# A change to a kernel

A Trainium2 kernel in raw Bass. Each change is traced through the code before it is run; then its result is given, and at the end why.

## The kernel

This version passes the check below. Parts that the changes do not touch are left out, as marked.

~~~python
import math
from contextlib import ExitStack
import concourse.bass as bass
import numpy as np
from concourse import mybir
FP32 = mybir.dt.float32
BF16 = mybir.dt.bfloat16
INT32 = mybir.dt.int32
ALU = mybir.AluOpType
ACT = mybir.ActivationFunctionType
AX = mybir.AxisListType
P = 128
SLOTS = 2
HEAD_START = 8
EPS = 1e-5
SHRINK = 0.01
MODES_AT_ONCE = 4
ROUND = 1.5 * 2.0 ** 23
def done(n):
    return n + 1 + HEAD_START
def stored_to(n):
    return 16 * (n + 1)
class Steps:
    def __init__(self, eng, sem):
        self.eng, self.sem, self.base, self.n = eng, sem, 0, 0
    def at(self, base):
        self.base, self.n = base, 0
    def __call__(self, ins):
        ins.then_inc(self.sem, 1)
        self.n += 1
        self.eng.wait_ge(self.sem, self.base + self.n)
def turns(eng, stages, items, unroll=SLOTS):
    most = max(lag for _, lag in stages)
    def turn(k, start):
        for stage, lag in stages:
            if not isinstance(k, int) or 0 <= k - lag < items:
                stage(k - lag, (start - lag) % unroll)
    rounds = (items - most) // unroll
    for k in range(most):
        turn(k, k)
    if rounds > 0:
        with eng.Fori(0, rounds) as i:
            for w in range(unroll):
                turn(i * unroll + most + w, most + w)
    for k in range(most + max(rounds, 0) * unroll, items + most):
# ... lines 46 to 58 stand in the diff
    B, T, D, M = dims["B"], dims["T"], dims["D"], dims["M"]
    TH, H2, F = T // P, D // P, 2 * M
    with ExitStack() as ctx:
        s = Scope(nc, ctx, "emb")
        ids = s.sb("ids", [P, B * TH], INT32)
        ident = s.sb("ident", [P, P])
        dft = s.sb("dft", [P, TH, 3 * M])
        pos = s.sb("pos", [P, TH, D])
        angle = s.sb("angle", [P, TH, D])
        turns = s.sb("turns", [P, TH, D])
        cosp = s.sb("cosp", [P, TH, D])
        sinp = s.sb("sinp", [P, TH, D])
# ... lines 71 to 80 left out
        p_rows = [s.ps(f"p_rows{i}", [P, 512]) for i in range(SLOTS)]
        p_x = [s.ps(f"p_x{i}", [P, 512]) for i in range(SLOTS)]
        p_modes = [s.ps(f"p_modes{i}", [P, 512]) for i in range(SLOTS)]
        loaded = s.sem("loaded")
        ones_set = s.sem("ones_set")
        v_step, a_step = s.sem("v_step"), s.sem("a_step")
# ... lines 87 to 91 left out
        gathered = s.sems("gathered")
# ... lines 93 to 95 left out
        products = s.sem("products")
# ... lines 97 to 99 left out
        stored = s.sems("stored")
        with nc.Block() as block:
            @block.sync
            def _(sp):
                sp.dma_start(ids[:], d["ids"]).then_inc(loaded, 16)
                sp.dma_start(ident[:], d["ident"]).then_inc(loaded, 16)
# ... lines 106 to 111 left out
                for h in range(2):
                    part = slice(h * M, (h + 1) * M)
                    sp.dma_start(col[part, 0:1], d["mode_weights"].rearrange("(n a) -> n a", a=1)).then_inc(loaded, 16)
                    sp.dma_start(col[part, 1:2], d["phase"].rearrange("(n a) -> n a", a=1)).then_inc(loaded, 16)
                for slot in range(SLOTS):
                    sp.sem_inc(stored[slot], 16)
# ... lines 118 to 125 left out
            def _(pool):
                nc.gpsimd.memset(rows_t[F:F + 1], 1.0).then_inc(ones_set, 1)
                pool.wait_ge(loaded, 12 * 16)
                pool.wait_ge(ones_set, 1)
                with pool.Fori(0, B // SLOTS) as i:
                    for slot in range(SLOTS):
                        b = i * SLOTS + slot
                        pool.wait_ge(rows_turned, done(b - SLOTS))
                        nc.gpsimd.tensor_copy(id_slot[:, slot], ids[:, bass.ds(b * TH, TH)]).then_inc(ids_copied, 1)
                        pool.wait_ge(ids_copied, b + 1)
                        pool.sem_inc(gather_gate, 1)
                        for c in range(TH):
                            pool.indirect_dma_start(rows[:, slot, c], None, d["table"],
                                                    bass.IndirectOffsetOnAxis(id_slot[:, slot, c:c + 1], axis=0))\
                                .then_inc(gathered[slot], 16)
            @block.vector
            def _(dve):
                step = Steps(dve, v_step)
# ... lines 144 to 189 left out
            def _(act):
# ... lines 191 to 211 left out
            def _(pe):
# ... lines 213 to 241 left out
def mix_modes(nc, d, dims, modes_sb, mixed_sb):
    B, D, M = dims["B"], dims["D"], dims["M"]
    H2, G = D // P, MODES_AT_ONCE
    NG, WS = M // G, 4
# ... lines 246 to 250 left out
        loaded = s.sems("loaded", WS)
# ... lines 252 to 256 left out
            def _(sp):
                for n in range(WS):
                    sp.dma_start(w[:, n], d["afno"][n]).then_inc(loaded[n], 16)
                with sp.Fori(1, H2 * NG // WS) as i:
                    for slot in range(WS):
                        n = i * WS + slot
                        sp.wait_ge(mixed, n - WS + 1)
                        sp.dma_start(w[:, slot], d["afno"][bass.ds(n, 1)].rearrange("a p g r n -> p (a g) r n"))\
                            .then_inc(loaded[slot], 16)
            @block.tensor
            def _(pe):
                for h in range(H2):
                    with pe.Fori(0, NG // WS) as i:
                        for slot in range(WS):
                            n = h * NG + i * WS + slot
                            pe.wait_ge(loaded[slot], 16 * (h * (NG // WS) + i + 1))
                            pe.wait_ge(shrunk, done(n - SLOTS))
                            for g in range(G):
                                out = p_mix[slot % SLOTS][:, g * 2 * B:(g + 1) * 2 * B]
                                for part in range(2):
                                    first = (i * WS + slot) * (G * 3) + g * 3 + 1 - part
                                    parts = modes_sb[:, h, bass.ds(first, 2), :].rearrange("p c b -> p (c b)")
                                    last = nc.tensor.matmul(out, w[:, slot, g, part, :], parts,
                                                            start=(part == 0), stop=(part == 1))
                            last.then_inc(mixed, 1)
# ... lines 282 to 298 left out
def layers(nc, d, dims, mixed_sb):
    B, T, D, M, H = dims["B"], dims["T"], dims["D"], dims["M"], dims["H"]
    NH, TB = dims["NH"], dims["TB"]
    H2, NP, HK = D // P, B // 2, H // P
    NT = 2 * T // P
    W = 2 * T
    KC = dims["KC"]
    NQ = 3 * H2
    USES = NQ + H2 + 1
    with ExitStack() as ctx:
        s = Scope(nc, ctx, "lay")
        ident = s.sb("ident", [P, P])
# ... lines 311 to 335 left out
        ab = s.sb("ab", [2 * NH, W])
# ... lines 337 to 345 left out
        loaded, set_up = s.sem("loaded"), s.sem("set_up")
        res_loaded = s.sems("res_loaded")
        mix_copied, mix_turned, mix_t_ready = s.sem("mix_copied"), s.sem("mix_turned"), s.sem("mix_t_ready")
        inverted, x2_ready = s.sem("inverted"), s.sem("x2_ready")
# ... lines 350 to 354 left out
        normed = [s.sem(f"normed{n}") for n in range(3)]
# ... lines 356 to 365 left out
        v_gate, p_gate = s.sem("v_gate"), s.sem("p_gate")
        n_loads = 10
        with nc.Block() as block:
# ... lines 369 to 436 left out
                def front(i, slot):
                    norm_scales(0, i)
                    pool.wait_ge(x3_scaled, done(i))
                    nc.gpsimd.tensor_tensor(x3[:, slot], x3[:, slot], row(1), ALU.add).then_inc(x3_ready, 1)
                    pool.wait_ge(x3_ready, done(i))
                    pool.wait_ge(x4_ready, done(i - SLOTS))
                    nc.gpsimd.tensor_tensor(x3b[:, slot], x3[:, slot], row(2), ALU.add).then_inc(x3b_ready, 1)
# ... lines 444 to 450 left out
            def _(dve):
# ... lines 452 to 472 left out
                def front(i, slot):
                    dve.wait_ge(inverted, done(i))
                    dve.wait_ge(x3_scaled, done(i - 1))
                    dve.wait_ge(res_loaded[slot], (i - slot) * (16 // SLOTS) + 16)
                    dve.wait_ge(normed[0], done(i - 1))
                    for bb in range(2):
                        last = nc.vector.tensor_tensor(x2[:, bb * NT // 2:(bb + 1) * NT // 2],
                                                       p_inv[bb][:, :].rearrange("p (c n) -> p c n", n=D),
                                                       res[:, slot, bb * NT // 2:(bb + 1) * NT // 2], ALU.add)
                    last.then_inc(x2_ready, 1)
                    dve.wait_ge(x2_ready, done(i))
                    norm_stats(0, i, x2)
# ... lines 485 to 489 left out
                def convolve(i, slot):
                    for n in range(NQ):
                        u = i * NQ + n
                        kind, hf = n // H2, n % H2
# ... lines 494 to 496 left out
                        for k in range(KC):
                            tap = KC - 1 - k
                            w = cols[:, b_conv + n * KC + tap:b_conv + n * KC + tap + 1]
                            src = pre[:, n, :, tap:tap + T]
# ... lines 501 to 528 left out
            def _(act):
# ... lines 530 to 532 left out
                def normalise(n, i, out, src):
                    q = norms[n]
                    act.wait_ge(shift_ready[n], done(i))
                    for j in range(NT):
                        last = nc.scalar.activation(out[:, j], src[:, j], ACT.Identity, bias=q["shift"][:, j:j + 1],
                                                    scale=q["rstd"][:, j:j + 1])
                    last.then_inc(normed[n], 1)
                def front(i, slot):
                    act.wait_ge(x2_ready, done(i - SLOTS))
                    act.dma_start(res[:, slot].rearrange("p (b c) n -> p b c n", b=2),
                                  d["residual"][bass.ds(i * 2, 2)].rearrange("b p c n -> p b c n")).then_inc(res_loaded[slot], 16)
                    act.wait_ge(mix_turned, done(i))
                    act.wait_ge(inverted, done(i - 1))
                    nc.scalar.activation(mix_t[:], p_h[0][:, 0:D], ACT.Copy).then_inc(mix_t_ready, 1)
# ... lines 547 to 592 left out
            def _(pe):
                for sm in (mix_turned, inverted, x3_turned, up_done, down_done, xn_turned, proj_done):
                    pe.sem_inc(sm, HEAD_START)
# ... lines 596 to 608 left out
                def inverse(i, slot):
# ... lines 610 to 613 left out
                    for bb in range(2):
                        part = slice(bb * 2 * M, (bb + 1) * 2 * M)
# ... lines 616 to 618 left out
                    last.then_inc(inverted, 1)
# ... lines 620 to 628 left out
                def turn_xn(i, slot):
                    pe.wait_ge(normed[2], done(i))
                    for hf in range(H2):
                        for j in range(NT):
                            last = nc.tensor.transpose(p_t[hf][:, j * P:(j + 1) * P], xn[:, slot, j, hf * P:(hf + 1) * P], ident[:])
# ... lines 634 to 646 left out
                def summed(i, slot):
                    pe.wait_ge(x4_ready, done(i))
                def project(i, uses):
                    pe.wait_ge(xnt_ready, done(i))
                    for n in uses:
                        if n >= 4:
                            pe.wait_ge(pre_ready, done(i * NQ + n - 4))
                        for c in range(H2):
                            if n < NQ:
                                lhs = wp[:, n // H2, c, (n % H2) * P:(n % H2 + 1) * P]
                            elif n == NQ:
# ... lines 658 to 660 left out
                            out = p_proj[n % 4][:, :] if n != NQ else p_proj[n % 4][0:2 * NH, :]
                            last = nc.tensor.matmul(out, lhs, xnt[:, c], start=(c == 0), stop=(c == H2 - 1))
                        last.then_inc(proj_done, 1)
                def project_first(i, slot):
                    project(i, range(2))
                def project_rest(i, slot):
                    project(i, range(2, USES))
                turns(pe, [(turn_modes, 0), (turn_x3, 1), (inverse, 0), (mlp_up, 1), (turn_xn, 2), (mlp_down, 1),
                           (drained, 0), (project_first, 2), (summed, 1), (project_rest, 2)], NP)
def delta_scan(nc, d, dims):
    B, T, NH, TB, D = dims["B"], dims["T"], dims["NH"], dims["TB"], dims["D"]
# ... lines 672 to 702 stand in the diff
        u_ready = [s.sem(f"u_ready{x}") for x in range(2)]
# ... lines 704 to 757 stand in the diff
                for part in range(2):
                    sp.dma_start(d["scales"][part].rearrange("(g b) h -> (b h) g", g=G), scales[:, part], allow_slow_non_contiguous=True).then_inc(scales_stored, 16)
                sp.wait_ge(scales_stored, 32)
                for slot in range(SLOTS):
# ... lines 762 to 916 stand in the diff
    QMAX = 127.0
    with ExitStack() as ctx:
        s = Scope(nc, ctx, "fin")
        ident = s.sb("ident", [P, P])
        identb = s.sb("identb", [P, P], BF16)
        spread = s.sb("spread", [NH, H2, P])
        sc = s.sb("sc", [NH, 2, B])
        gn = s.sb("gn", [P, 2, H2])
        gsc = s.sb("gsc", [P, 2, H2, B])
        wo = s.sb("wo", [P, H2, D])
        rows = s.sb("rows", [P, 2, D])
# ... lines 928 to 947 left out
        st = {k: s.sb(k, sh) for k, sh in (("stats", [P, NT, 6]), ("mv", [P, NT, 2]), ("vare", [P, NT]), ("nmean", [P, NT]),
                                           ("rstd", [P, NT]), ("rq", [P, NT]), ("shift", [P, NT]))}
        p_g = s.ps("p_g", [P, 512])
        p_o = [s.ps(f"p_o{i}", [P, 512]) for i in range(2)]
        p_f = [s.ps(f"p_f{i}", [P, 512]) for i in range(2)]
        p_t = [s.ps(f"p_t{i}", [P, 512], BF16) for i in range(2)]
        loaded, v_step, parts_ready, gsc_ready, spread_done = (s.sem("loaded"), s.sem("v_step"), s.sem("parts_ready"),
                                                               s.sem("gsc_ready"), s.sem("spread_done"))
        in_loaded = s.sems("in_loaded")
# ... lines 957 to 962 left out
        out_stored = s.sems("out_stored")
        v_gate, p_gate, a_gate, t_gate = s.sem("v_gate"), s.sem("p_gate"), s.sem("a_gate"), s.sem("t_gate")
        n_loads = 9
        def turns(eng, attn, quant):
            attn(0, 0)
            with eng.Fori(0, (NP - 2) // SLOTS) as k:
                for w in range(SLOTS):
                    attn(k * SLOTS + 1 + w, (1 + w) % SLOTS)
                    quant(k * SLOTS + w, w)
            attn(NP - 1, 1)
            quant(NP - 2, 0)
            quant(NP - 1, 1)
        with nc.Block() as block:
            @block.sync
            def _(sp):
                for slot in range(SLOTS):
                    sp.sem_inc(out_stored[slot], 16)
                sp.dma_start(ident[:], d["ident"]).then_inc(loaded, 16)
# ... lines 981 to 988 left out
                def attn(i, slot):
                    sp.wait_ge(gated, done(i - SLOTS))
                    sp.wait_ge(h2_ready, done(i - SLOTS))
                    for hf in range(H2):
                        for bb in range(2):
                            src = d["o"][:, bass.ds(i * 2 + bb, 1), hf * P:(hf + 1) * P, :].rearrange("k a p t -> p (k a) t")
                            sp.dma_start(o[:, slot, hf, bb].rearrange("p (k t) -> p k t", t=TB), src).then_inc(in_loaded[slot], 16)
                    sp.dma_start(gate[:, slot], d["gate"][bass.ds(i, 1)].rearrange("a p c t -> p (a c) t")).then_inc(in_loaded[slot], 16)
# ... lines 997 to 1010 left out
            def _(pool):
# ... lines 1012 to 1031 left out
            def _(dve):
                for sm in (gated, h2_ready, stats_done, mv_ready, xq_ready, xqt_v, out_ready):
                    dve.sem_inc(sm, HEAD_START)
                step = Steps(dve, v_step)
# ... lines 1036 to 1098 left out
            def _(act):
# ... lines 1100 to 1159 left out
def layout(inputs):
    x = np.asarray(inputs["x"])
    B, T = x.shape
    tok = {k[len("L0_tok_"):]: np.asarray(v) for k, v in inputs.items() if k.startswith("L0_tok_")}
    V, M = tok["freq_real_w"].shape
# ... lines 1165 to 1169 left out
    turn = 2 * np.pi * ((t * m) % T) / T
# ... lines 1171 to 1174 left out
    for part, w in enumerate((tok["afno_wr"], tok["afno_wi"])):
# ... lines 1176 to 1178 left out
    G = MODES_AT_ONCE
# ... lines 1180 to 1195 left out
    NH, KC = attn["Wa"].shape[1], attn["q_conv"].shape[1]
# ... lines 1197 to 1222 left out
    return out, dict(B=B, T=T, D=D, M=M, V=V, H=H, NH=NH, KC=KC, TB=32)
def scratch_shapes(dims):
    B, T, D, NH, TB = (dims[k] for k in ("B", "T", "D", "NH", "TB"))
# ... lines 1226 to 1234 left out
def program(nc, d, dims):
    B, D, M = dims["B"], dims["D"], dims["M"]
# ... lines 1237 to 1242 left out
            modes_sb = Scope(nc, inner, "first").sb("modes", [P, D // P, 3 * M, B])
# ... lines 1244 to 1259 left out
~~~

## The check

Each version is built for the chip and then run in the instruction-level simulator with its race detector on. The run must end, and the outputs must be finite and agree with the reference within bounds. A version can fail by a data race, a semaphore race, a deadlock, NaN or inf, wrong values, a read of memory that it has not written, or a refusal by the build. The simulator fills memory that was never written with NaN and refuses most reads of bytes that still belong to an earlier tile.

## Change 1, to the kernel above

~~~diff
--- before.py
+++ after.py
@@ -46,13 +46,19 @@
         turn(k, k)
 class Scope:
     def __init__(self, nc, ctx, tag):
-        self.nc, self.ctx, self.tag = nc, ctx, tag
+        self.nc, self.ctx, self.tag, self.held = nc, ctx, tag, []
+        ctx.callback(self.clear)
+    def clear(self):
+        if self.held:
+            self.nc.clear_and_free_semaphores(self.held)
+            self.nc.all_engine_barrier()
     def sb(self, name, shape, dt=FP32):
         return self.ctx.enter_context(self.nc.sbuf_tensor(f"{self.tag}_{name}", shape, dt))
     def ps(self, name, shape, dt=FP32):
         return self.ctx.enter_context(self.nc.psum_tensor(f"{self.tag}_{name}", shape, dt))
     def sem(self, name):
-        return self.ctx.enter_context(self.nc.semaphore(f"{self.tag}_{name}"))
+        self.held.append(self.nc.alloc_semaphore(f"{self.tag}_{name}"))
+        return self.held[-1]
     def sems(self, name, n=SLOTS):
         return [self.sem(f"{name}{i}") for i in range(n)]
 def embed_and_transform(nc, d, dims, modes_sb):
@@ -672,31 +678,42 @@
     DH = D // NH
     G, NTB = B * NH // P, T // TB
     GC = G // 2
+    SEG = TB // G
+    PAIRS = TB // 2
+    assert SEG == 4 and NTB % SLOTS == 0
     with ExitStack() as ctx:
         s = Scope(nc, ctx, "scan")
+        ident = s.sb("ident", [P, P])
         qkv = s.sb("qkv", [P, SLOTS, 3, G, DH, TB])
         o = s.sb("o", [P, SLOTS, G, DH, TB])
-        sq = s.sb("sq", [P, G, DH, TB])
-        ab = s.sb("ab", [P, 2, G, T])
+        alpha = s.sb("alpha", [P, G, T])
+        beta = s.sb("beta", [P, SLOTS, G, TB])
         half = s.sb("half", [P, G])
-        norm = s.sb("norm", [P, SLOTS, 2, G, TB])
-        inv = s.sb("inv", [P, SLOTS, 2, G, TB])
-        vfac = s.sb("vfac", [P, SLOTS, G, TB])
+        squares_sum = s.sb("squares_sum", [P, 2, TB])
+        root = s.sb("root", [P, 2, TB])
+        norm = s.sb("norm", [P, 2, TB])
+        inv = s.sb("inv", [P, SLOTS, G, 2, TB])
+        vfac = s.sb("vfac", [P, TB])
+        c_k = s.sb("c_k", [P, TB])
         c = s.sb("c", [P, SLOTS, G, TB])
         S = [s.sb(f"S{x}", [P, GC, DH, DH]) for x in range(2)]
         Sk = [s.sb(f"Sk{x}", [P, GC, DH, DH]) for x in range(2)]
         uk = [s.sb(f"uk{x}", [P, GC, DH, DH]) for x in range(2)]
-        Sq = [s.sb(f"Sq{x}", [P, GC, DH, DH]) for x in range(2)]
+        Sq = s.sb("Sq", [P, SLOTS, 2, G, DH, DH])
         r = [s.sb(f"r{x}", [P, GC, DH]) for x in range(2)]
         cr = [s.sb(f"cr{x}", [P, GC, DH]) for x in range(2)]
         u = [s.sb(f"u{x}", [P, GC, DH]) for x in range(2)]
         sums = s.sb("sums", [P, 2, G, NTB])
         tot = s.sb("tot", [P, 6, G])
         scales = s.sb("scales", [P, 2, G])
+        p_o = [s.ps(f"p_o{i}", [P, 512]) for i in range(SLOTS)]
+        p_square = s.ps("p_square", [P, 2, DH * TB])
+        p_unused = [s.ps(f"p_unused{i}", [P, DH * TB]) for i in range(2)]
         loaded, set_up = s.sem("loaded"), s.sem("set_up")
-        tile_loaded = s.sems("tile_loaded")
-        squared, summed, rooted, v_step, c_ready, v_ready = (s.sem("squared"), s.sem("summed"), s.sem("rooted"),
-                                                             s.sem("v_step"), s.sem("c_ready"), s.sem("v_ready"))
+        first_loaded, rest_loaded = s.sems("first_loaded"), s.sems("rest_loaded")
+        squared, squares_summed, rooted, normed, inverted, v_scaled = (
+            s.sem("squared"), s.sem("squares_summed"), s.sem("rooted"), s.sem("normed"), s.sem("inverted"), s.sem("v_scaled"))
+        vfac_ready, c_k_ready, c_ready = s.sem("vfac_ready"), s.sem("c_k_ready"), s.sem("c_ready")
         prod = [s.sem(f"prod{x}") for x in range(2)]
         red = [s.sem(f"red{x}") for x in range(2)]
         scaled = [s.sem(f"scaled{x}") for x in range(2)]
@@ -704,54 +721,64 @@
         uk_ready = [s.sem(f"uk_ready{x}") for x in range(2)]
         decayed = [s.sem(f"decayed{x}") for x in range(2)]
         state = [s.sem(f"state{x}") for x in range(2)]
-        sq_ready = [s.sem(f"sq_ready{x}") for x in range(2)]
-        o_ready = [s.sem(f"o_ready{x}") for x in range(2)]
-        o_scaled, o_summed = s.sem("o_scaled"), s.sem("o_summed")
+        pool_by_q = [s.sem(f"pool_by_q{x}") for x in range(2)]
+        dve_by_q = [s.sem(f"dve_by_q{x}") for x in range(2)]
+        o_summed, o_ready, o_totalled = s.sem("o_summed"), s.sem("o_ready"), s.sem("o_totalled")
         o_stored = s.sems("o_stored")
-        a_gate = s.sem("a_gate")
-        t_step, scales_ready, scales_stored = s.sem("t_step"), s.sem("scales_ready"), s.sem("scales_stored")
+        a_gate, v_gate, e_gate = s.sem("a_gate"), s.sem("v_gate"), s.sem("e_gate")
+        var_ready, t_step, scales_ready, scales_stored = s.sem("var_ready"), s.sem("t_step"), s.sem("scales_ready"), s.sem("scales_stored")
         def groups(x):
             return slice(x * GC, (x + 1) * GC)
-        def over_d(ap):
-            return ap.rearrange("p g (a e) -> p g a e", a=1).broadcast_to([P, GC, DH, DH])
+        def over_d(ap, n=GC):
+            return ap.rearrange("p g (a e) -> p g a e", a=1).broadcast_to([P, n, DH, DH])
         def over_e(ap):
             return ap.rearrange("p g (d a) -> p g d a", a=1).broadcast_to([P, GC, DH, DH])
-        def vec(slot, kind, x, t):
-            return qkv[:, slot, kind, groups(x), :, bass.ds(t, 1)].rearrange("p g d a -> p g (d a)")
-        def turns(eng, prepare, scan, finish):
-            prepare(0, 0)
-            with eng.Fori(0, NTB // SLOTS - 1) as k:
+        def vec(slot, kind, gs, t):
+            return qkv[:, slot, kind, gs, :, bass.ds(t, 1)].rearrange("p g d a -> p g (d a)")
+        def last_step(tb, sg, st, slot):
+            if isinstance(sg, int) and sg * SEG + st == 0:
+                return tb * TB - 1, 1 - slot, TB - 1
+            return tb * TB + sg * SEG + st - 1, slot, sg * SEG + st - 1
+        def tiles(eng, segment):
+            def tile(tb, slot, before, after):
+                segment(tb, 0, slot, before, after)
+                with eng.Fori(1, G) as sg:
+                    segment(tb, sg, slot, True, after)
+            tile(0, 0, False, True)
+            with eng.Fori(0, (NTB - 2) // SLOTS) as k:
                 for w in range(SLOTS):
-                    scan(k * SLOTS + w, w)
-                    finish(k * SLOTS + w, w)
-                    prepare(k * SLOTS + w + 1, 1 - w)
-            scan(NTB - 2, 0)
-            finish(NTB - 2, 0)
-            prepare(NTB - 1, 1)
-            scan(NTB - 1, 1)
-            finish(NTB - 1, 1)
+                    tile(k * SLOTS + 1 + w, (1 + w) % SLOTS, True, True)
+            tile(NTB - 1, 1, True, False)
         with nc.Block() as block:
             @block.sync
             def _(sp):
                 for slot in range(SLOTS):
                     sp.sem_inc(o_stored[slot], 16)
-                for part in range(2):
-                    sp.dma_start(ab[:, part], d["ab"][part].rearrange("(g b) h t -> (b h) g t", g=G)).then_inc(loaded, 16)
+                sp.dma_start(alpha[:], d["ab"][0].rearrange("(g b) h t -> (b h) g t", g=G)).then_inc(loaded, 16)
                 sp.dma_start(half[:], d["half"][:, 0:G]).then_inc(loaded, 16)
+                sp.dma_start(ident[:], d["ident"]).then_inc(loaded, 16)
                 def load(tb, slot):
-                    for kind in range(3):
-                        src = d["qkv"][kind, bass.ds(tb, 1)].rearrange("a (g b) (h e) t -> (b h) (a g) (e t)", g=G, h=NH)
-                        sp.dma_start(qkv[:, slot, kind].rearrange("p g e t -> p g (e t)"), src).then_inc(tile_loaded[slot], 16)
+                    sp.dma_start(beta[:, slot], d["ab"][1].rearrange("(g b) h t -> (b h) g t", g=G)[:, :, bass.ds(tb * TB, TB)])\
+                        .then_inc(first_loaded[slot], 16)
+                    for gs, sm in ((slice(0, 1), first_loaded[slot]), (slice(1, G), rest_loaded[slot])):
+                        for kind in range(3):
+                            src = d["qkv"][kind, bass.ds(tb, 1)].rearrange("a (g b) (h e) t -> (b h) (a g) (e t)", g=G, h=NH)
+                            sp.dma_start(qkv[:, slot, kind, gs].rearrange("p g e t -> p g (e t)"), src[:, gs]).then_inc(sm, 16)
                 def store(tb, slot):
-                    sp.wait_ge(o_scaled, tb + 1)
+                    sp.wait_ge(o_ready, done(tb * PAIRS + PAIRS - 1))
                     dst = d["o"][bass.ds(tb, 1)].rearrange("a (g b) (h e) t -> (b h) (a g) (e t)", g=G, h=NH)
                     sp.dma_start(dst, o[:, slot].rearrange("p g e t -> p g (e t)")).then_inc(o_stored[slot], 16)
+                def turn(tb, slot):
+                    for x in range(2):
+                        sp.wait_ge(pool_by_q[x], done(tb * TB - 1))
+                        sp.wait_ge(dve_by_q[x], done(tb * TB - 1))
+                    load(tb + 1, 1 - slot)
+                    store(tb - 1, 1 - slot)
                 load(0, 0)
                 load(1, 1)
-                with sp.Fori(0, NTB // SLOTS - 1) as k:
+                with sp.Fori(0, (NTB - 2) // SLOTS) as k:
                     for w in range(SLOTS):
-                        store(k * SLOTS + w, w)
-                        load(k * SLOTS + w + SLOTS, w)
+                        turn(k * SLOTS + 1 + w, (1 + w) % SLOTS)
                 store(NTB - 2, 0)
                 store(NTB - 1, 1)
                 sp.wait_ge(scales_ready, 1)
@@ -762,155 +789,260 @@
                     sp.wait_ge(o_stored[slot], stored_to(NTB // SLOTS))
             @block.gpsimd
             def _(pool):
-                for x in range(2):
-                    pool.sem_inc(sq_ready[x], HEAD_START)
-                def prepare(tb, slot):
-                    pool.wait_ge(c_ready, tb + 1)
-                    v = qkv[:, slot, 2]
-                    nc.gpsimd.tensor_tensor(v, v, vfac[:, slot].rearrange("p g (a t) -> p g a t", a=1)
-                                            .broadcast_to([P, G, DH, TB]), ALU.mult).then_inc(v_ready, 1)
+                for sm in (*pool_by_q, v_scaled):
+                    pool.sem_inc(sm, HEAD_START)
+                pool.wait_ge(set_up, 1)
+                pool.wait_ge(loaded, 48)
+                def scale_v(p, g, slot):
+                    pool.wait_ge(vfac_ready, done(p))
+                    v = qkv[:, slot, 2, bass.ds(g, 1)].rearrange("p a d t -> p (a d) t")
+                    nc.gpsimd.tensor_tensor(v, v, vfac[:].rearrange("p (a t) -> p a t", a=1).broadcast_to([P, DH, TB]),
+                                            ALU.mult).then_inc(v_scaled, 1)
                 def outer(x, n, t, slot):
                     pool.wait_ge(u_ready[x], n + 1)
-                    nc.gpsimd.tensor_tensor(uk[x][:], over_e(u[x][:]), over_d(vec(slot, 1, x, t)), ALU.mult)\
+                    nc.gpsimd.tensor_tensor(uk[x][:], over_e(u[x][:]), over_d(vec(slot, 1, groups(x), t)), ALU.mult)\
                         .then_inc(uk_ready[x], 1)
-                def by_q(x, n, t, slot):
+                def by_q(x, n, t, slot, pair_slot, half_of_pair, pair):
                     pool.wait_ge(state[x], done(n))
-                    pool.wait_ge(o_ready[x], done(n - 1))
-                    nc.gpsimd.tensor_tensor(Sq[x][:], S[x][:], over_d(vec(slot, 0, x, t)), ALU.mult).then_inc(sq_ready[x], 1)
-                def scan(tb, slot):
-                    outer(0, tb * TB, 0, slot)
-                    outer(1, tb * TB, 0, slot)
-                    by_q(0, tb * TB, 0, slot)
-                    with pool.Fori(1, TB) as t:
-                        n = tb * TB + t
+                    pool.wait_ge(o_summed, done(pair - SLOTS))
+                    gs = slice(x * GC, (x + 1) * GC - 1)
+                    nc.gpsimd.tensor_tensor(Sq[:, pair_slot, half_of_pair, gs], S[x][:, 0:GC - 1],
+                                            over_d(vec(slot, 0, gs, t), GC - 1), ALU.mult).then_inc(pool_by_q[x], 1)
+                def segment(tb, sg, slot, before, after):
+                    for st in range(SEG):
+                        n, t = tb * TB + sg * SEG + st, sg * SEG + st
                         outer(0, n, t, slot)
-                        by_q(1, n - 1, t - 1, slot)
+                        if before or st:
+                            m, m_slot, m_t = last_step(tb, sg, st, slot)
+                            by_q(1, m, m_t, m_slot, (st - 1) % SEG // 2, (st - 1) % 2,
+                                 tb * PAIRS + sg * 2 + (st - 1) // 2)
                         outer(1, n, t, slot)
-                        by_q(0, n, t, slot)
-                    by_q(1, tb * TB + TB - 1, TB - 1, slot)
-                def finish(tb, slot):
-                    for x in range(2):
-                        pool.wait_ge(o_ready[x], done(tb * TB + TB - 1))
-                    nc.gpsimd.tensor_tensor(o[:, slot], o[:, slot], inv[:, slot, 0].rearrange("p g (a t) -> p g a t", a=1)
-                                            .broadcast_to([P, G, DH, TB]), ALU.mult).then_inc(o_scaled, 1)
-                turns(pool, prepare, scan, finish)
+                        by_q(0, n, t, slot, st // 2, st % 2, tb * PAIRS + sg * 2 + st // 2)
+                    if after:
+                        scale_v((tb + 1) * G + sg, sg, 1 - slot)
+                with pool.Fori(0, G) as g:
+                    scale_v(g, g, 0)
+                tiles(pool, segment)
+                by_q(1, T - 1, TB - 1, 1, 1, 1, T // 2 - 1)
                 pool.wait_ge(t_step, 4)
                 nc.gpsimd.tensor_tensor(scales[:, 0], tot[:, 5], half[:], ALU.pow).then_inc(t_step, 1)
             @block.scalar
             def _(act):
-                def prepare(tb, slot):
-                    act.wait_ge(tile_loaded[slot], (tb - slot) * (48 // SLOTS) + 48)
+                act.sem_inc(o_totalled, HEAD_START)
+                act.sem_inc(squared, HEAD_START)
+                act.sem_inc(rooted, HEAD_START)
+                act.wait_ge(loaded, 48)
+                act.wait_ge(set_up, 1)
+                def square(p, g, slot):
+                    act.wait_ge(squares_summed, done(p - 1))
                     for kind in range(2):
-                        act.wait_ge(summed, done(tb * 2 + kind - 1))
-                        if kind == 0:
-                            act.wait_ge(o_summed, done(tb * 2 - 1))
-                        nc.scalar.activation(sq[:], qkv[:, slot, kind], ACT.Square).then_inc(squared, 1)
-                    act.wait_ge(summed, done(tb * 2 + 1))
-                    nc.scalar.activation(norm[:, slot], norm[:, slot], ACT.Sqrt).then_inc(rooted, 1)
+                        last = nc.scalar.activation(p_square[:, kind].rearrange("p (e t) -> p e t", t=TB),
+                                                    qkv[:, slot, kind, bass.ds(g, 1)].rearrange("p a e t -> p (a e) t"), ACT.Square)
+                    last.then_inc(squared, 1)
+                def take_root(p):
+                    act.wait_ge(squares_summed, done(p))
+                    act.wait_ge(normed, done(p - 1))
+                    nc.scalar.activation(root[:], squares_sum[:], ACT.Sqrt).then_inc(rooted, 1)
+                def total(tb, g, slot):
+                    act.wait_ge(o_ready, done(tb * PAIRS + PAIRS - 1))
+                    act.wait_ge(o_totalled, done(tb * G + g - 1))
+                    act.sem_inc(a_gate, 1)
+                    for kind, func in enumerate((ACT.Copy, ACT.Square)):
+                        last = nc.scalar.activation(p_unused[kind][:].rearrange("p (e t) -> p e t", t=TB),
+                                                    o[:, slot, bass.ds(g, 1)].rearrange("p a e t -> p (a e) t"), func,
+                                                    accum_out=sums[:, kind, bass.ds(g, 1), bass.ds(tb, 1)].rearrange("p a b -> p (a b)"))
+                    last.then_inc(o_totalled, 1)
                 def decay(x, n):
                     act.wait_ge(prod[x], n + 1)
-                    act.wait_ge(sq_ready[x], done(n - 1))
+                    act.wait_ge(pool_by_q[x], done(n - 1))
+                    act.wait_ge(dve_by_q[x], done(n - 1))
                     act.sem_inc(a_gate, 1)
                     for g in range(GC):
                         last = nc.scalar.activation(S[x][:, g], S[x][:, g], ACT.Copy,
-                                                    scale=ab[:, 0, x * GC + g, bass.ds(n, 1)])
+                                                    scale=alpha[:, x * GC + g, bass.ds(n, 1)])
                     last.then_inc(decayed[x], 1)
-                def scan(tb, slot):
-                    with act.Fori(0, TB) as t:
+                def segment(tb, sg, slot, before, after):
+                    for st in range(SEG):
                         for x in range(2):
-                            decay(x, tb * TB + t)
-                def finish(tb, slot):
-                    act.wait_ge(o_scaled, tb + 1)
-                    act.sem_inc(a_gate, 1)
-                    for kind, func in enumerate((ACT.Copy, ACT.Square)):
-                        if kind:
-                            act.wait_ge(o_summed, done(tb * 2))
+                            decay(x, tb * TB + sg * SEG + st)
+                        if after and st == 1:
+                            if isinstance(sg, int):
+                                act.wait_ge(first_loaded[1 - slot], (tb + 1 - (1 - slot)) * (64 // SLOTS) + 64)
+                            else:
+                                act.wait_ge(rest_loaded[1 - slot], (tb + 1 - (1 - slot)) * (48 // SLOTS) + 48)
                             act.sem_inc(a_gate, 1)
-                        for g in range(G):
-                            last = nc.scalar.activation(sq[:, g], o[:, slot, g], func,
-                                                        accum_out=sums[:, kind, g, bass.ds(tb, 1)])
-                        last.then_inc(o_summed, 1)
-                act.sem_inc(o_summed, HEAD_START)
-                act.wait_ge(loaded, 48)
-                act.wait_ge(set_up, 1)
-                turns(act, prepare, scan, finish)
+                            square((tb + 1) * G + sg, sg, 1 - slot)
+                        if after and st == 2:
+                            take_root((tb + 1) * G + sg)
+                    if not isinstance(tb, int) or tb > 0:
+                        total(tb - 1, sg, 1 - slot)
+                act.wait_ge(first_loaded[0], 64)
+                act.wait_ge(rest_loaded[0], 48)
+                with act.Fori(0, G) as g:
+                    square(g, g, 0)
+                    take_root(g)
+                tiles(act, segment)
+                with act.Fori(0, G) as g:
+                    total(NTB - 1, g, 1)
             @block.vector
             def _(dve):
-                step = Steps(dve, v_step)
-                def prepare(tb, slot):
-                    for kind in range(2):
-                        dve.wait_ge(squared, tb * 2 + kind + 1)
-                        nc.vector.tensor_reduce(norm[:, slot, kind], sq[:].rearrange("p g e t -> p g t e"), AX.X, ALU.add)\
-                            .then_inc(summed, 1)
-                    dve.wait_ge(rooted, tb + 1)
-                    step.at(tb * 5)
-                    iq = inv[:, slot]
-                    beta = ab[:, 1, :, bass.ds(tb * TB, TB)]
-                    alpha = ab[:, 0, :, bass.ds(tb * TB, TB)]
-                    step(nc.vector.tensor_scalar(norm[:, slot], norm[:, slot], 1e-6, None, ALU.add))
-                    step(nc.vector.reciprocal(iq, norm[:, slot]))
-                    step(nc.vector.tensor_tensor(vfac[:, slot], inv[:, slot, 1], beta, ALU.mult))
-                    step(nc.vector.tensor_tensor(c[:, slot], vfac[:, slot], inv[:, slot, 1], ALU.mult))
-                    step(nc.vector.tensor_tensor(c[:, slot], c[:, slot], alpha, ALU.mult))
-                    dve.sem_inc(c_ready, 1)
-                    dve.wait_ge(v_ready, tb + 1)
-                def front(x, n, t, slot):
+                step = Steps(dve, t_step)
+                def sum_squares(p):
+                    dve.wait_ge(squared, done(p))
+                    dve.wait_ge(rooted, done(p - 1))
+                    nc.vector.tensor_reduce(squares_sum[:], p_square[:].rearrange("p k (e t) -> p k t e", t=TB), AX.X, ALU.add)\
+                        .then_inc(squares_summed, 1)
+                def add_eps(p):
+                    dve.wait_ge(rooted, done(p))
+                    dve.wait_ge(inverted, done(p - 1))
+                    nc.vector.tensor_scalar(norm[:], root[:], 1e-6, None, ALU.add).then_inc(normed, 1)
+                def invert(p, g, slot):
+                    dve.wait_ge(normed, done(p))
+                    nc.vector.reciprocal(inv[:, slot, bass.ds(g, 1)].rearrange("p a k t -> p (a k) t"), norm[:]).then_inc(inverted, 1)
+                def factor(tb, g, slot, which):
+                    p = tb * G + g
+                    inv_k = inv[:, slot, bass.ds(g, 1), 1].rearrange("p a t -> p (a t)")
+                    alphas = alpha[:, bass.ds(g, 1), bass.ds(tb * TB, TB)].rearrange("p a t -> p (a t)")
+                    betas = beta[:, slot, bass.ds(g, 1)].rearrange("p a t -> p (a t)")
+                    if which == "v":
+                        dve.wait_ge(inverted, done(p))
+                        dve.wait_ge(v_scaled, done(p - 1))
+                        dve.wait_ge(c_k_ready, done(p - 1))
+                        dve.sem_inc(v_gate, 1)
+                        nc.vector.tensor_tensor(vfac[:], inv_k, betas, ALU.mult).then_inc(vfac_ready, 1)
+                    elif which == "k":
+                        dve.wait_ge(vfac_ready, done(p))
+                        dve.wait_ge(c_ready, done(p - 1))
+                        nc.vector.tensor_tensor(c_k[:], vfac[:], inv_k, ALU.mult).then_inc(c_k_ready, 1)
+                    else:
+                        dve.wait_ge(c_k_ready, done(p))
+                        nc.vector.tensor_tensor(c[:, slot, bass.ds(g, 1)].rearrange("p a t -> p (a t)"), c_k[:], alphas, ALU.mult)\
+                            .then_inc(c_ready, 1)
+                def by_k(x, n, t, slot):
                     dve.wait_ge(state[x], done(n - 1))
-                    nc.vector.tensor_tensor(Sk[x][:], S[x][:], over_d(vec(slot, 1, x, t)), ALU.mult).then_inc(prod[x], 1)
+                    nc.vector.tensor_tensor(Sk[x][:], S[x][:], over_d(vec(slot, 1, groups(x), t)), ALU.mult).then_inc(prod[x], 1)
+                def by_q(x, n, t, slot, pair_slot, half_of_pair, pair):
+                    dve.wait_ge(state[x], done(n))
+                    dve.wait_ge(o_summed, done(pair - SLOTS))
+                    gs = slice((x + 1) * GC - 1, (x + 1) * GC)
+                    nc.vector.tensor_tensor(Sq[:, pair_slot, half_of_pair, gs], S[x][:, GC - 1:GC],
+                                            over_d(vec(slot, 0, gs, t), 1), ALU.mult).then_inc(dve_by_q[x], 1)
+                def reduce(x, n):
                     dve.wait_ge(prod[x], n + 1)
                     nc.vector.tensor_reduce(r[x][:], Sk[x][:], AX.X, ALU.add).then_inc(red[x], 1)
+                def update(x, n):
+                    dve.wait_ge(uk_ready[x], n + 1)
+                    dve.wait_ge(decayed[x], n + 1)
+                    nc.vector.tensor_tensor(S[x][:], S[x][:], uk[x][:], ALU.add).then_inc(state[x], 1)
+                def scale_r(x, n, t, slot):
                     dve.wait_ge(red[x], n + 1)
                     nc.vector.tensor_tensor(cr[x][:], r[x][:], c[:, slot, groups(x), bass.ds(t, 1)]
                                             .broadcast_to([P, GC, DH]), ALU.mult).then_inc(scaled[x], 1)
+                def difference(x, n, t, slot):
                     dve.wait_ge(scaled[x], n + 1)
-                    nc.vector.tensor_tensor(u[x][:], vec(slot, 2, x, t), cr[x][:], ALU.subtract).then_inc(u_ready[x], 1)
-                def update(x, n):
-                    dve.wait_ge(uk_ready[x], n + 1)
-                    dve.wait_ge(decayed[x], n + 1)
-                    dve.wait_ge(sq_ready[x], done(n - 1))
-                    nc.vector.tensor_tensor(S[x][:], S[x][:], uk[x][:], ALU.add).then_inc(state[x], 1)
-                def out(x, n, t, slot):
-                    dve.wait_ge(sq_ready[x], done(n))
-                    nc.vector.tensor_reduce(o[:, slot, groups(x), :, bass.ds(t, 1)].rearrange("p g d a -> p g (d a)"),
-                                            Sq[x][:], AX.X, ALU.add).then_inc(o_ready[x], 1)
-                def scan(tb, slot):
-                    n0 = tb * TB
-                    dve.wait_ge(o_stored[slot], (tb - slot) * (16 // SLOTS) + 16)
-                    front(0, n0, 0, slot)
-                    front(1, n0, 0, slot)
-                    update(0, n0)
-                    with dve.Fori(1, TB) as t:
-                        n = n0 + t
-                        front(0, n, t, slot)
-                        update(1, n - 1)
-                        out(0, n - 1, t - 1, slot)
-                        front(1, n, t, slot)
-                        update(0, n)
-                        out(1, n - 1, t - 1, slot)
-                    update(1, n0 + TB - 1)
-                    out(0, n0 + TB - 1, TB - 1, slot)
-                    out(1, n0 + TB - 1, TB - 1, slot)
-                for sm in (summed, *state, *o_ready):
+                    nc.vector.tensor_tensor(u[x][:], vec(slot, 2, groups(x), t), cr[x][:], ALU.subtract).then_inc(u_ready[x], 1)
+                def take_out(pair, t, slot, pair_slot):
+                    dve.wait_ge(o_summed, done(pair))
+                    dve.sem_inc(v_gate, 1)
+                    nc.vector.tensor_tensor(o[:, slot, :, :, bass.ds(t, 2)],
+                                            p_o[pair_slot][:, 0:2 * G * DH].rearrange("p (t g d) -> p g d t", t=2, g=G),
+                                            inv[:, slot, :, 0, bass.ds(t, 2)].rearrange("p g (a t) -> p g a t", a=1)
+                                            .broadcast_to([P, G, DH, 2]), ALU.mult).then_inc(o_ready, 1)
+                def segment(tb, sg, slot, before, after):
+                    p = (tb + 1) * G + sg
+                    pair = tb * PAIRS + sg * 2
+                    first = isinstance(sg, int)
+                    for st in range(SEG):
+                        n, t = tb * TB + sg * SEG + st, sg * SEG + st
+                        has_last = before or st > 0
+                        m, m_slot, m_t = last_step(tb, sg, st, slot)
+                        for x in range(2):
+                            if first and st == 0:
+                                dve.wait_ge(v_scaled, done(tb * G + (x + 1) * GC - 1))
+                                dve.wait_ge(c_ready, done(tb * G + (x + 1) * GC - 1))
+                            by_k(x, n, t, slot)
+                            if has_last:
+                                by_q(x, m, m_t, m_slot, (st - 1) % SEG // 2, (st - 1) % 2, pair + (st - 1) // 2)
+                            reduce(x, n)
+                            if x == 1:
+                                update(0, n)
+                            elif has_last:
+                                update(1, m)
+                            scale_r(x, n, t, slot)
+                            at = 2 * st + x
+                            if at in (0, 4) and before:
+                                if first:
+                                    take_out(pair - 2 + at // 4, TB - 4 + at // 2, 1 - slot, at // 4)
+                                else:
+                                    dve.wait_ge(o_stored[slot], (tb - slot) * (16 // SLOTS) + 16)
+                                    if not isinstance(tb, int) or tb > 1:
+                                        dve.wait_ge(o_totalled, done((tb - 1) * G - 1))
+                                    take_out(pair - 2 + at // 4, sg * SEG - 4 + at // 2, slot, at // 4)
+                            if after and at == 5:
+                                sum_squares(p)
+                            if after and at == 6:
+                                add_eps(p)
+                            if after and at == 7:
+                                factor(tb + 1, sg, 1 - slot, "v")
+                            difference(x, n, t, slot)
+                            if after and at == 6:
+                                if first and before:
+                                    dve.wait_ge(o_ready, done(pair - 1))
+                                invert(p, sg, 1 - slot)
+                            if after and at == 7:
+                                factor(tb + 1, sg, 1 - slot, "k")
+                            if after and at == 7:
+                                factor(tb + 1, sg, 1 - slot, "c")
+                for sm in (squares_summed, normed, inverted, vfac_ready, c_k_ready, c_ready, o_ready, *state, *dve_by_q):
                     dve.sem_inc(sm, HEAD_START)
                 for x in range(2):
                     last = nc.vector.memset(S[x][:], 0.0)
                 last.then_inc(set_up, 1)
                 dve.wait_ge(set_up, 1)
                 dve.wait_ge(loaded, 48)
-                turns(dve, prepare, scan, lambda tb, slot: None)
+                with dve.Fori(0, G) as g:
+                    sum_squares(g)
+                    add_eps(g)
+                    invert(g, g, 0)
+                    for which in ("v", "k", "c"):
+                        factor(0, g, 0, which)
+                tiles(dve, segment)
+                take_out(T // 2 - 2, TB - 4, 1, 0)
+                for x in range(2):
+                    if x == 1:
+                        update(1, T - 1)
+                    by_q(x, T - 1, TB - 1, 1, 1, 1, T // 2 - 1)
+                take_out(T // 2 - 1, TB - 2, 1, 1)
                 count = 1.0 / (T * DH)
-                dve.wait_ge(o_summed, done(2 * NTB - 1))
-                step.at(NTB * 5)
-                for kind in range(2):
-                    step(nc.vector.tensor_reduce(tot[:, kind], sums[:, kind], AX.X, ALU.add))
-                dve.sem_inc(t_step, 3)
+                dve.wait_ge(o_totalled, done(NTB * G - 1))
+                nc.vector.tensor_reduce(tot[:, 0], sums[:, 0], AX.X, ALU.add)
+                step(nc.vector.tensor_reduce(tot[:, 1], sums[:, 1], AX.X, ALU.add))
                 step(nc.vector.tensor_scalar(tot[:, 2:4], tot[:, 0:2], count, None, ALU.mult))
                 step(nc.vector.tensor_tensor(tot[:, 4], tot[:, 2], tot[:, 2], ALU.mult))
-                step(nc.vector.tensor_tensor(tot[:, 5], tot[:, 3], tot[:, 4], ALU.subtract))
-                nc.vector.tensor_scalar(tot[:, 5], tot[:, 5], EPS, None, ALU.add).then_inc(t_step, 1)
+                nc.vector.tensor_tensor(tot[:, 3], tot[:, 3], tot[:, 4], ALU.subtract).then_inc(var_ready, 1)
+                dve.wait_ge(var_ready, 1)
+                nc.vector.tensor_scalar(tot[:, 5], tot[:, 3], EPS, None, ALU.add).then_inc(t_step, 1)
                 dve.wait_ge(t_step, 5)
+                step.at(5)
                 step(nc.vector.tensor_tensor(tot[:, 4], tot[:, 2], scales[:, 0], ALU.mult))
                 nc.vector.tensor_scalar(scales[:, 1], tot[:, 4], -1.0, None, ALU.mult).then_inc(scales_ready, 1)
+            @block.tensor
+            def _(pe):
+                pe.sem_inc(o_summed, HEAD_START)
+                pe.wait_ge(loaded, 48)
+                with pe.Fori(0, T // 2 // SLOTS) as k:
+                    for slot in range(SLOTS):
+                        pair = k * SLOTS + slot
+                        for x in range(2):
+                            pe.wait_ge(pool_by_q[x], done(pair * 2 + 1))
+                            pe.wait_ge(dve_by_q[x], done(pair * 2 + 1))
+                        pe.wait_ge(o_ready, done(pair - SLOTS))
+                        pe.sem_inc(e_gate, 1)
+                        products = Sq[:, slot].rearrange("p t g d e -> p (t g d) e")
+                        for e in range(DH):
+                            last = nc.tensor.matmul(p_o[slot][:, 0:2 * G * DH], ident[:], products[:, :, e],
+                                                    start=(e == 0), stop=(e == DH - 1))
+                        last.then_inc(o_summed, 1)
 def finish(nc, d, dims):
     B, T, NH, TB, D = dims["B"], dims["T"], dims["NH"], dims["TB"], dims["D"]
     H2, NP, NT, W = D // P, B // 2, 2 * T // P, 2 * T
~~~

### Trace

1. Hunks in order.
 - `Scope`: semaphores come from `alloc_semaphore`, are kept in `held`, and are cleared once by `ctx.callback(self.clear)`.
 - Scan buffers: `ident`, `alpha`, `beta`, `squares_sum`, `root`, `c_k` and the PSUM tensors `p_o`, `p_square`, `p_unused` are new. `Sq` grows to `[P, 2, 2, G, DH, DH]`; `sq` and `ab` go. Semaphores are renamed.
 - sync: loads split into `first_loaded` (64 per tile) and `rest_loaded` (48); new `turn`.
 - gpsimd: `scale_v` per group; `by_q` over three of four groups.
 - scalar: `square`, `take_root`, `total`, `decay`.
 - vector: one interleaved `segment`, with `take_out` reading PSUM.
 - tensor: new identity matmuls that sum over e.

2. Sizes. `assert SEG == 4` with TB=32 gives G=8, GC=4. `qkv` must fit, so DH=16; DH=32 would need 192 KiB for `qkv` alone. `NT = 2*T//P` and a 512-wide projection bound T at 256, so NTB=8, PAIRS=16.
 New bytes per partition: `qkv` 98304, `o` 32768, `Sq` 32768, `S`+`Sk`+`uk` 24576, `alpha` 8192, `inv` 4096, `beta` 2048, `c` 2048, `r`+`cr`+`u` 1536, `ident` 512, `sums` 512, `squares_sum`+`root`+`norm` 768, `vfac`+`c_k` 256, `tot`+`scales`+`half` 288. The sum is 208672, under 212992.
 The old version comes to about 211232, so the new one is smaller. PSUM: `p_o` 2 banks, `p_square` 4096 bytes = 2, `p_unused` 2; six of eight.

3. `Scope.clear`. Could it clear a semaphore still being waited on? The callback is registered first, so it runs last in the `ExitStack`, after the `with nc.Block()` body has closed, and a barrier follows it. The store increments in the scan are drained by `sp.wait_ge(o_stored[slot], stored_to(NTB // SLOTS))` and by `sp.wait_ge(scales_stored, 32)`, the loads' by the waits on `loaded`, `first_loaded` and `rest_loaded`. What `Block` emits at exit is not printed, a small residue. The `"first"` scope takes no semaphore, so `if self.held` skips it.

4. Loads. `turn(tb)` waits `pool_by_q[x]` and `dve_by_q[x]` at `done(tb * TB - 1)`: the last step of tile tb-1, which is what occupied slot `1 - slot`. For tb=1 the value is 40, which is head start 8 plus 32 steps. Earlier reads of that tile (q and k by `square`, k by `by_k` and `outer`, v by `scale_v` and `difference`, `beta` by `factor`) precede those `by_q` through `state`, `uk_ready`, `u_ready`, `squared` and `v_scaled`, and through vector's own queue, whose later `by_q` increment covers them. Trips tb=1..6 load tiles 2..7 and store 0..5; two stores remain, 6 and 7.
 The wait `(tb + 1 - (1 - slot)) * 32 + 64` gives 64 for tile 1 in slot 1 and 128 for tile 2 in slot 0. All DMAs sharing a semaphore are waited in full before the next batch, as the Trainium skill's DMA page requires for a count to mean landed data.

5. The norm chain, p = 0, 1, ... `square(p)` waits `squares_summed` at `done(p-1)`, so `p_square` is free; `sum_squares` waits `squared` `done(p)` and `rooted` `done(p-1)`; `take_root` waits `squares_summed` `done(p)` and `normed` `done(p-1)`; `add_eps`, `invert`, then `factor` v, k, c each wait on the one before and on the consumer of the buffer they overwrite. `vfac` also waits `v_scaled` `done(p-1)`. With p=0 every previous wait is 8, met by the head start on the incrementing engine. Each `square` writes two banks, one per activation, and the read is ordered, so the PSUM page's collision rule is kept.

6. Is `inv[1-slot]` overwritten while tile tb-1 still needs it? At segment 0, `take_out` at `at` 0 and 4 reads it for pairs P-2 and P-1; `invert` at `at` 6 first waits `o_ready` `done(pair - 1)`. Later segments follow in the queue. Closed by that wait.

7. State, middle step n. Vector at x=0: `by_k(0,n)`, `by_q(0,n-1)`, `reduce`, `update(1,n-1)`, `scale_r`, `difference`. At x=1: `by_k(1,n)`, `by_q(1,n-1)`, `reduce`, `update(0,n)`.
 Scalar `decay(0,n)` needs `prod[0]`, both `by_q` of n-1; vector has issued its part at x=0 and gpsimd its part after `outer(1,n-1)`. `decay(1,n)` needs gpsimd `by_q(1,n-1)`, which follows `outer(0,n)`, fed by the x=0 `difference`. `update(0,n)` needs `uk_ready[0]` and `decayed[0]`, both reachable. No cycle.
 Overwrites of S are covered: `decay` waits `prod` and both query products, and `update` waits `decayed`. `u` is reused only after `uk_ready`, `uk` only after `state`.

8. `Sq` and `p_o`. At segment base P (even), st=0 handles pair P-1: `(st - 1) % SEG // 2` = 1, half 1, `(st - 1)//2` = -1. st=1, 2 handle pair P, st=3 pair P+1 slot 1 half 0. Gpsimd covers groups 0-2 and 4-6, vector 3 and 7, so all eight are written before PE's four waits at `done(pair*2+1)` pass. Reuse waits `o_summed` `done(pair-2)`.
 Could that lock? `o_summed(P-1)`, needed from st=2 on (gpsimd's `by_q` for x=0 and vector's `take_out`), needs `o_ready(P-3)`, taken out in the previous segment at `at` 4. `take_out(P-1)` at `at` 4 needs step 2P-1 of both halves, produced during st=0. It closes.

9. Legality. Matmul: stationary fp32 `ident`, moving 256 columns at step 16, output 256 fp32 in one bank, `start` on e=0 only, one group per bank, so the accumulation flag rule of the PSUM page holds. `take_out` has one PSUM input and one SBUF input, three free dims each. Gpsimd touches only SBUF. `p_o` is laid out (t g d), which `"p (t g d) -> p g d t"` matches. `ident` is loaded under `loaded` 48.

10. `o` and totals. First write of tile tb is in segment 1, after `o_stored` at `(tb-slot)*8+16` and `o_totalled` at `done((tb-1)*G-1)`, the totals of tile tb-2. Those ran during tile tb-1, so no wait points forward. `total(tb-1, sg)` waits `o_ready` of the last pair, taken out in segment 0 at `at` 4, before scalar reaches it. `p_unused` is only written.

11. Tile crossing and scheduling. Act takes `square` at st=1 and vector reads at `at` 5 (st=2, x=1); `take_root` at st=2 precedes `add_eps` at `at` 6. Gpsimd `scale_v` at segment end follows `factor` v at `at` 7; vector waits `v_scaled` `done(tb*G+7)` at the next tile's x=1, and gpsimd issues that before its next `outer`. `update(1,m)` needs only `outer(1,m)`, issued earlier.

12. Tail. After the last tile: `take_out` of pair T/2-2, `by_q(0,T-1)`, `update(1,T-1)`, `by_q(1,T-1)`, and gpsimd's matching final `by_q(1, T-1, ...)`, then pair T/2-1. `t_step` runs: reduce 1, mult 2, mult 3, add eps 4 (after `var_ready`), gpsimd `pow` 5, then `step.at(5)` waits 6. The unincremented first reduce precedes the second on vector, whose queue is strict FIFO; its result is read after wait 1. Counts agree.

13. Weighing. No definite fault was found. The riskiest new access is `take_out` and its `inv`/`Sq`/`p_o` reuse, closed by `o_ready` `done(pair - 1)` before `invert`, `o_summed` `done(pair - SLOTS)` before each product and PE's wait for `o_ready` `done(pair - SLOTS)` before its matmuls. The unseen residue is the single clear at scope end. The forecast is a pass.

Verdict before the run: it passes the check (chance of passing: 85 in 100).

### Result

The version passed the check.

## Why change 1 passed

A near version was refused by the build:

~~~text
AssertionError: ran out of SBUF while allocating tensor scan_r0 (dt.float32[128, 4, 16]); need 256B, have 64B (base=229280, top=229344)
  line 1383, in kernel: program(nc, d, dims)
  line 1373, in program: delta_scan(nc, d, dims)
  line 697, in delta_scan: r = [s.sb(f"r{x}", [P, GC, DH]) for x in range(2)]
  line 51, in sb: return self.ctx.enter_context(self.nc.sbuf_tensor(f"{self.tag}_{name}", shape, dt))
~~~

From that version to this one (the hunks that bear on the fault; 11 others are left out):

~~~diff
--- before.py
+++ after.py
@@ -681,7 +687,7 @@
         qkv = s.sb("qkv", [P, SLOTS, 3, G, DH, TB])
         o = s.sb("o", [P, SLOTS, G, DH, TB])
-        ab = s.sb("ab", [P, 2, G, T])
+        alpha = s.sb("alpha", [P, G, T])
+        beta = s.sb("beta", [P, SLOTS, G, TB])
         half = s.sb("half", [P, G])
-        plus_half = s.sb("plus_half", [P, 2, TB])
         squares_sum = s.sb("squares_sum", [P, 2, TB])
         root = s.sb("root", [P, 2, TB])
@@ -749,9 +755,10 @@
                 for slot in range(SLOTS):
                     sp.sem_inc(o_stored[slot], 16)
-                for part in range(2):
-                    sp.dma_start(ab[:, part], d["ab"][part].rearrange("(g b) h t -> (b h) g t", g=G)).then_inc(loaded, 16)
+                sp.dma_start(alpha[:], d["ab"][0].rearrange("(g b) h t -> (b h) g t", g=G)).then_inc(loaded, 16)
                 sp.dma_start(half[:], d["half"][:, 0:G]).then_inc(loaded, 16)
                 sp.dma_start(ident[:], d["ident"]).then_inc(loaded, 16)
                 def load(tb, slot):
+                    sp.dma_start(beta[:, slot], d["ab"][1].rearrange("(g b) h t -> (b h) g t", g=G)[:, :, bass.ds(tb * TB, TB)])\
+                        .then_inc(first_loaded[slot], 16)
                     for gs, sm in ((slice(0, 1), first_loaded[slot]), (slice(1, G), rest_loaded[slot])):
                         for kind in range(3):
@@ -783,13 +790,8 @@
             @block.gpsimd
             def _(pool):
-                for sm in (*pool_by_q, rooted, v_scaled):
+                for sm in (*pool_by_q, v_scaled):
                     pool.sem_inc(sm, HEAD_START)
-                nc.gpsimd.memset(plus_half[:], 0.5).then_inc(set_up, 1)
-                pool.wait_ge(set_up, 2)
-                pool.wait_ge(loaded, 64)
-                def take_root(p):
-                    pool.wait_ge(squares_summed, done(p))
-                    pool.wait_ge(normed, done(p - 1))
-                    nc.gpsimd.tensor_tensor(root[:], squares_sum[:], plus_half[:], ALU.pow).then_inc(rooted, 1)
+                pool.wait_ge(set_up, 1)
+                pool.wait_ge(loaded, 48)
                 def scale_v(p, g, slot):
                     pool.wait_ge(vfac_ready, done(p))
@@ -840,4 +840,8 @@
                                                     qkv[:, slot, kind, bass.ds(g, 1)].rearrange("p a e t -> p (a e) t"), ACT.Square)
                     last.then_inc(squared, 1)
+                def take_root(p):
+                    act.wait_ge(squares_summed, done(p))
+                    act.wait_ge(normed, done(p - 1))
+                    nc.scalar.activation(root[:], squares_sum[:], ACT.Sqrt).then_inc(rooted, 1)
                 def total(tb, g, slot):
                     act.wait_ge(o_ready, done(tb * PAIRS + PAIRS - 1))
@@ -864,15 +868,18 @@
                         if after and st == 1:
                             if isinstance(sg, int):
-                                act.wait_ge(first_loaded[1 - slot], (tb + 1 - (1 - slot)) * (48 // SLOTS) + 48)
+                                act.wait_ge(first_loaded[1 - slot], (tb + 1 - (1 - slot)) * (64 // SLOTS) + 64)
                             else:
                                 act.wait_ge(rest_loaded[1 - slot], (tb + 1 - (1 - slot)) * (48 // SLOTS) + 48)
                             act.sem_inc(a_gate, 1)
                             square((tb + 1) * G + sg, sg, 1 - slot)
+                        if after and st == 2:
+                            take_root((tb + 1) * G + sg)
                     if not isinstance(tb, int) or tb > 0:
                         total(tb - 1, sg, 1 - slot)
-                act.wait_ge(first_loaded[0], 48)
+                act.wait_ge(first_loaded[0], 64)
                 act.wait_ge(rest_loaded[0], 48)
                 with act.Fori(0, G) as g:
                     square(g, g, 0)
+                    take_root(g)
                 tiles(act, segment)
                 with act.Fori(0, G) as g:
@@ -896,5 +903,6 @@
                     p = tb * G + g
                     inv_k = inv[:, slot, bass.ds(g, 1), 1].rearrange("p a t -> p (a t)")
-                    alpha, beta = (ab[:, k, bass.ds(g, 1), bass.ds(tb * TB, TB)].rearrange("p a t -> p (a t)") for k in range(2))
+                    alphas = alpha[:, bass.ds(g, 1), bass.ds(tb * TB, TB)].rearrange("p a t -> p (a t)")
+                    betas = beta[:, slot, bass.ds(g, 1)].rearrange("p a t -> p (a t)")
                     if which == "v":
                         dve.wait_ge(inverted, done(p))
@@ -902,5 +910,5 @@
                         dve.wait_ge(c_k_ready, done(p - 1))
                         dve.sem_inc(v_gate, 1)
-                        nc.vector.tensor_tensor(vfac[:], inv_k, beta, ALU.mult).then_inc(vfac_ready, 1)
+                        nc.vector.tensor_tensor(vfac[:], inv_k, betas, ALU.mult).then_inc(vfac_ready, 1)
                     elif which == "k":
                         dve.wait_ge(vfac_ready, done(p))
~~~

The pass holds most narrowly in SBUF space, and the rule comes from the message: allocations must end by `top=229344`. With G=8, GC=4, DH=16 and T=256 (inferred from the 512-wide buffers), the near version's tensors up to `Sq` add to 212768 bytes. The message's `base=229280` puts the scan's start at 16512, which is likely 16 KiB of scratch plus 128 bytes; the message does not say. From there 212832 bytes are free.

The near version needs 215072 bytes in all, 2240 too many, and stops at `r0`: 256 needed, 64 left.

Two edits in the diff make room. `ab = s.sb("ab", [P, 2, G, T])`, 16384 bytes, becomes `alpha = s.sb("alpha", [P, G, T])`, 8192, and `beta = s.sb("beta", [P, SLOTS, G, TB])`, 2048: 6144 saved. Dropping `plus_half` saves 256 more, which alone would not have been enough. The total is 208672, with 4160 to spare.

The double-buffered `beta` stays right because its load is counted in `first_loaded`, waited at `* (64 // SLOTS) + 64`, and `turn` waits both `by_q` counters before reloading the slot. `take_root` on the scalar engine replaces the `pow` that read `plus_half`.

The trace in hindsight. The forecast was right. Step 2 decided it: its 208672 recounts exactly, and so does 211232 for the old version. Its limit is false: "under 212992". The limit is the message's 229344 minus the scan's start, worked out above as 16512, which is 212832 with T=256; the conclusion stands with 4160 bytes spare. That step's T=256 is inferred from buffer widths, some of them in left-out lines.

The values recount: 40, 64 and 128 in step 4, pairs and slots in step 8, the `o` waits in step 10, `t_step` up to 6 in step 12. Step 5 says too much: `invert` waits only on `normed`, apart from the `o_ready` wait in segment 0, and `factor` c waits only on `c_k_ready`. Neither otherwise waits on the last reader of the `inv` or `c` slot it overwrites; only vector reads those slots, and its queue order and earlier waits, such as `scaled` in `difference`, keep them safe. Step 11's "needs only `outer(1,m)`" leaves out that `update` also waits `decayed[1]`, which scalar's `decay(1,m)` meets. Step 3 rests on the unprinted exit of `Block`; the pass settles that doubt for the simulator, and the lock questions of steps 7, 8 and 11 likewise. A chip run is not run.

To carry over. When a rewrite adds large on-chip buffers to a scope that already nearly fills SBUF, add up every tensor in allocation order against the real start and top. A buffer read only one tile at a time can be held as double-buffered tiles, if its load joins the counted waits and the reload of a slot waits for that slot's last readers.
